# A change to a kernel

A Trainium2 kernel in raw Bass. Each change is traced through the code before it is run; then its result is given, and at the end why.

## The inputs

The reference program's inputs, by name, type and shape:

~~~text
L0_attn_x: float32 [8, 1024, 256]
L0_attn_Wq: float32 [256, 256]
L0_attn_Wk: float32 [256, 256]
L0_attn_Wv: float32 [256, 256]
L0_attn_Wo: float32 [256, 256]
L0_attn_Wa: float32 [256, 16]
L0_attn_ba: float32 [16]
L0_attn_Wb: float32 [256, 16]
L0_attn_bb: float32 [16]
L0_attn_Wgd: float32 [256, 128]
L0_attn_Wgu: float32 [128, 256]
L0_attn_rms_w: float32 [16, 16]
L0_attn_qcw: float32 [256, 4]
L0_attn_qcb: float32 [256]
L0_attn_kcw: float32 [256, 4]
L0_attn_kcb: float32 [256]
L0_attn_vcw: float32 [256, 4]
L0_attn_vcb: float32 [256]
L0_ffn_gate_w: float32 [256, 8]
L0_ffn_w1: float32 [8, 256, 512]
L0_ffn_b1: float32 [8, 512]
L0_ffn_ln1_g: float32 [8, 512]
L0_ffn_ln1_b: float32 [8, 512]
L0_ffn_w2: float32 [8, 512, 256]
L0_ffn_b2: float32 [8, 256]
L0_ffn_ln_g: float32 [256]
L0_ffn_ln_b: float32 [256]
~~~

## The kernel

This version passes the check below. Parts that the changes do not touch are left out, as marked.

~~~python
from contextlib import ExitStack
import concourse.bass as bass
from concourse import mybir
F32 = mybir.dt.float32
F16 = mybir.dt.float16
I32 = mybir.dt.int32
ALU = mybir.AluOpType
ACT = mybir.ActivationFunctionType
AX = mybir.AxisListType.X
P = 128
B, T, D = 8, 1024, 256
H, DH = 16, 16
E, HID = 8, 512
TB = 128
NB = T // TB
KC = D // P
MC = HID // P
TAPS = 4
HALO = TAPS - 1
GRP = 3 * KC
HB = B // 2
HT = HB * TB
NG = NB * B
NTOK = NG * P
ROWS = 512
TILES = 2 * NTOK // ROWS + E - 1
SLOTS = TILES * ROWS
XW = D + 1
BIG = 32768.0
RING = 4
FRING = 8
UNITS = 2 * GRP + 2 + 2 + 4
STORED = UNITS - 2
CH = 4
NCH = TB // CH
PAIRS = CH * (CH - 1) // 2
PAIRD = PAIRS + CH
QG = 2
NQ = NCH // QG
POOL_TAPS = 3
QRING = 4
STEPS = 12
Q_UNITS = {49: 1, 50: 2, 53: 3, 58: 4, 61: 5, 62: 6, 64: 7, 66: 8, 68: 9, 70: 10, 71: 11, 76: 12, 80: 13, 82: 14, 83: 15, 84: 16,
     114: 17, 119: 18, 121: 19, 123: 20, 125: 21, 126: 22, 128: 23, 130: 24, 132: 25, 137: 26, 140: 27, 142: 28, 144: 29,
     146: 30, 147: 31, 148: 32}
Q_SCATTER = 44
Q_HALVES = {0: 45, 1: 46, 2: 48, 14: 49, 15: 50, 16: 51, 17: 52, 18: 53, 19: 54, 20: 55, 21: 56, 22: 57, 23: 58, 24: 59, 25: 61, 26:
     62, 27: 64, 40: 65, 41: 66, 42: 67, 43: 68, 44: 69, 45: 71, 46: 72, 47: 73, 48: 74, 49: 75, 50: 76, 51: 77, 52: 78, 53:
     80, 65: 81, 66: 82, 67: 83, 68: 84, 69: 85, 70: 86, 71: 87, 72: 88, 73: 89, 74: 90, 75: 91, 76: 92, 77: 93}
Q_NORM = 113
Q_TILES = {0: 95, 1: 96, 18: 97, 19: 98, 21: 99, 23: 100, 25: 101, 27: 102, 29: 103, 31: 104, 32: 105, 34: 106, 36: 107, 38: 108,
     40: 109, 42: 110, 44: 111, 45: 112, 62: 113}
Q_LAST = {0: 115, 1: 116, 3: 117, 6: 118, 8: 119, 11: 120, 13: 121, 16: 122, 18: 123, 21: 124, 23: 125, 26: 126, 28: 127, 30: 128}
LN_EPS = 1e-5
RMS_EPS = 1e-6
NORM_MIN = 1e-12
MAGIC = float(0x5F3759DF)
def bass_delta_moe(nc, x, wqkv, cw, wab, wgd, wgu, wo, gate, w1, w2, b2, rows, cols, out):
    ctx = ExitStack()
    with ctx:
        def sb(name, shape, dt=F32):
            return ctx.enter_context(nc.sbuf_tensor(name, shape, dt))
        def ps(name, shape, dt=F32):
            return ctx.enter_context(nc.psum_tensor(name, shape, dt))
        def sem(name):
            return ctx.enter_context(nc.semaphore(name))
        def dram(name, shape, dt=F32):
            return nc.dram_tensor(name, shape, dt, kind="Internal").ap()
        qkv_dram = dram("qkv_scratch", (NB, 3, B, H * DH, TB))
        ab_dram = dram("ab_scratch", (NB, 2, B, H, TB))
        o_dram = dram("o_scratch", (NB, B, H * DH, TB))
        gate_dram = dram("gate_scratch", (NB, KC, P, B * TB))
        xn_dram = dram("xn_scratch", (NG, P, D))
        xh_dram = dram("xh_scratch", (NG, P, D))
        xs_dram = dram("xs_scratch", (SLOTS, XW))
        ys_dram = dram("ys_scratch", (SLOTS, D))
        z_dram = dram("z_scratch", (NG, P, D))
        ecol_dram = dram("ecol_scratch", (E, P, 2 * MC))
        b1_dram = dram("b1_scratch", (E, HID))
        brow_dram = dram("brow_scratch", (E, 2, HID + D), F16)
# ... lines 81 to 90 left out
        WPW = KC * TAPS * 3 * D
        wp_flat = sb("wp", [P, 2 * WPW], F16)
# ... lines 93 to 99 left out
        wo_sb = sb("wo_sb", [P, KC, D])
# ... lines 101 to 103 left out
        rows_sb = sb("rows_sb", [P, 2, D])
        NCOL = cols.shape[1]
# ... lines 106 to 109 left out
        ECOL = 3 * MC
# ... lines 111 to 116 left out
        x_in = row_flat[:, 0:RING * D].rearrange("p (r d) -> p r d", r=RING)
        xn_row = row_flat[:, RING * D:2 * RING * D].rearrange("p (r d) -> p r d", r=RING)
        rowpair = row_flat[:, :].rearrange("p (r a w) -> p r a w", r=RING, a=2)
        xhl = sb("xhl", [P, RING, 2 * D], F16)
# ... lines 121 to 124 left out
        xT_flat = sb("xT", [P, 2 * 2 * KC * B * (HALO + TB)], F16)
# ... lines 126 to 130 left out
        o_out = sb("o_out", [P, DH, TB])
        prod_q = sb("prod_q", [P, QRING, QG * CH * DH * DH])
        q_flat = prod_q[:, :, :].rearrange("p h x -> p (h x)")
        og_parts = q_flat[:, 0:4 * HT].rearrange("p (n c) -> p n c", n=4)
        og = wp_flat[:, 2 * KC * B * TB:4 * KC * B * TB].bitcast(F32).rearrange("p (k c) -> p k c", k=KC)
        shifted = og_parts[:, 0, :].rearrange("p (g e) -> p g e", e=E)
        expd = og_parts[:, 1, :].rearrange("p (g e) -> p g e", e=E)
        tot = og_parts[:, 2, :].rearrange("p (e g) -> p e g", e=E)
# ... lines 139 to 163 left out
        CSQ = CH * DH * DH
# ... lines 165 to 178 left out
        HG = NG // 4
# ... lines 180 to 185 left out
        XTW = 2 * 2 * KC * ROWS
# ... lines 187 to 197 left out
        act_sb = passing[:, 2 * HID:2 * HID + 2 * MC * 2 * P].rearrange("p (a m t) -> p a m t", a=2, m=MC)
        y_sb = row_flat[:, 0:4 * D].rearrange("p (u c d) -> p u c d", u=2, c=2)
        fstat = sb("fstat", [P, RING, 6])
        s_sb = xT_flat[:, 0:4 * D].bitcast(F32).rearrange("p (a d) -> p a d", a=2)
        oT_v = wp_flat[:, 0:2 * KC * B * TB].bitcast(F32).rearrange("p (g b t) -> p g b t", g=KC, b=B)
        x_ps = ps("x_ps", [P, 2, HT], F16)
        h_ps = ps("h_ps", [P, 2, HT])
# ... lines 205 to 211 left out
        def unit_ps(i):
            return h_ps[:, i, :] if i < 2 else t_ps[:, 2 * (i - 2):2 * (i - 1), :].rearrange("p a b -> p (a b)")
        xtr_ps = x_ps[:, 0, :].rearrange("p (h k t) -> p h k t", h=2, k=KC)
        so_ps = (y_ps[:, 0, :], h_ps[:, 0, 0:D])
# ... lines 216 to 221 left out
        gmax gexp dgate sel_ready pre_full ddisp pos_ready et_ready
        pair_in0 pair_in1 pair_in2 pair_in3 pair_w scat0 scat1 scat2 scat3
        xe_in0 xe_in1 w1_e0 w1_e1 w2_e0 w2_e1 x_tr x_ev wt_done h_full sq_done var_done r_done t_done t_tr g_done y_full y_ev y_out0 y_out1
        fx_in0 fx_in1 fx_in2 fx_in3 fx_in4 fx_in5 fx_in6 fx_in7 ga0 ga1 ga2 ga3 ga4 ga5 ga6 ga7 fsum fneg fctr fsum2 fvar frstd z_norm fmul z_ready z_silu
        z_out0 z_out1 z_out2 z_out3
        og_in oT_in og_done s_full s_free ax_in0 ax_in1 ax_in2 ax_in3 a_mul res_done out0 out1 out2 out3""".split()
        s = {n: sem(n) for n in names}
        def ring(name, n=RING):
            return [s[f"{name}{i}"] for i in range(n)]
        x_in_s, xn_out_s, xh_out_s, stage_out_s = ring("x_in"), ring("xn_out"), ring("xh_out"), ring("stage_out")
        pair_in_s, scat_s, fx_in_s, ga_s = ring("pair_in"), ring("scat"), ring("fx_in", FRING), ring("ga", FRING)
        z_out_s, ax_in_s, out_s = ring("z_out"), ring("ax_in"), ring("out")
        w1_raw_s, w1_out_s = ring("w1_raw", 4), ring("w1_out", 2)
        xe_in_s, w1_e_s, w2_e_s, y_out_s = ring("xe_in", 2), ring("w1_e", 2), ring("w2_e", 2), ring("y_out", 2)
        N_CONST = 10
        N_IN = 9
        N_STORE = NB * STORED
        def stage_index(tau, w):
            return tau * STORED + (w if w < 2 * GRP else w - 2)
# ... lines 241 to 251 left out
        wtap_v = qg[:, :, :, :].rearrange("p n i c -> p (n i c)")[:, 0:3 * D]
        def f_in(g):
            return (x_in, xn_row)[g % FRING // RING][:, g % RING, :]
        block = ctx.enter_context(nc.Block())
        def tile_of(dram_, n):
            tau, b = n // B, n % B
            return dram_[b, tau * TB:(tau + 1) * TB, :]
        @block.sync
        def _(sp):
            sp.dma_start(cols_sb[:, :], cols).then_inc(s["w_in"], 16)
            for n in range(RING):
                sp.dma_start(x_in[:, n, :], tile_of(x, n)).then_inc(x_in_s[n], 16)
            sp.dma_start(taps_b, cw.rearrange("(o k) c -> o k c", o=1).broadcast_to([P, TAPS, 3 * D])).then_inc(s["w_in"], 16)
            sp.dma_start(wqkv_raw, wqkv.rearrange("(k p) c -> p k c", p=P)).then_inc(s["w_in"], 16)
# ... lines 266 to 268 left out
            sp.dma_start(wgu_sb[:, :], wgu).then_inc(s["w_in"], 16)
            sp.dma_start(wo_sb[:, :, :], wo.rearrange("(k p) c -> p k c", p=P)).then_inc(s["w_in"], 16)
            sp.dma_start(rows_sb[:, :, :], rows.rearrange("(o r) d -> o r d", o=1).broadcast_to([P, 2, D])).then_inc(s["w_in"], 16)
            def w1_load(e):
                for k in range(KC):
                    r = (e % 2) * KC + k
                    sp.dma_start(w1_raw[:, r, :], w1[e, k * P:(k + 1) * P, :]).then_inc(w1_raw_s[r], 16)
            def w1_store(e):
                sp.wait_ge(s["w1_split"], e + 1)
                sp.dma_start(w1_dram[e], w1_parts[:, e % 2, :, :, :].rearrange("p h k c -> p (h k c)")).then_inc(w1_out_s[e % 2], 16)
                if e + 2 < E:
                    w1_load(e + 2)
# ... lines 281 to 287 left out
            def row_step(n):
                sl = n % RING
                sp.wait_ge(s["xn_ready"], n + 1)
                if n + RING < NG:
                    sp.dma_start(x_in[:, sl, :], tile_of(x, n + RING)).then_inc(x_in_s[sl], 16)
                sp.dma_start(xn_dram[n], xn_row[:, sl, :]).then_inc(xn_out_s[sl], 16)
                sp.wait_ge(s["xlo_ready"], n + 1)
                sp.dma_start(xh_dram[n], xhl[:, sl, :].bitcast(F32)).then_inc(xh_out_s[sl], 16)
            def unit_store(tau, w):
                if 2 * GRP <= w < 2 * GRP + 2:
# ... lines 298 to 315 left out
            def stage_total(slot, upto):
                n = 0
                for i in range(slot, upto, RING):
                    w = i % STORED
                    n += 32 if 2 * GRP <= w < 2 * GRP + 2 else 16
                return n
            def load_heads(tau):
                for sl in range(RING):
                    sp.wait_ge(stage_out_s[sl], stage_total(sl, tau * STORED + 2 * GRP + 2))
                if tau >= 1:
                    sp.wait_ge(s["heads_free"], tau)
                for src, dst in ((1, 0), (0, 1), (2, 2)):
                    sp.dma_start(kqv[:, dst, :, :].rearrange("p d t -> p (d t)"),
                                 qkv_dram[tau, src].rearrange("b (h d) t -> (b h) (d t)", h=H)).then_inc(s["heads_in"], 16)
                for which, dst in ((0, decay[:, :]), (1, beta[:, :])):
                    sp.dma_start(dst, ab_dram[tau, which].rearrange("b h t -> (b h) t")).then_inc(s["heads_in"], 16)
            def store_o(tau):
                sp.wait_ge(s["o_ready"], tau + 1)
                sp.dma_start(o_dram[tau].rearrange("b (h j) t -> (b h) (j t)", h=H),
                             o_out[:, :, :].rearrange("p j t -> p (j t)")).then_inc(s["o_out"], 16)
# ... lines 336 to 372 left out
            def pair_load(g):
                sl = g % RING
                if g >= RING:
                    sp.wait_ge(scat_s[sl], g // RING * 32)
                for a in range(2):
                    sp.dma_start(rowpair[:, sl, a, 0:D], xh_dram[g]).then_inc(pair_in_s[sl], 16)
# ... lines 379 to 392 left out
            def load_rows(k):
                sl = k % 2
                if k >= 2:
                    sp.wait_ge(s["x_tr"], 2 * (k - 1))
                    sp.wait_ge(s["wt_done"], k - 1)
                sp.dma_start(x_e[:, sl, :, :], xs_dram.rearrange("(k c p) w -> k p c w", c=MC, p=P)[k]).then_inc(xe_in_s[sl], 16)
# ... lines 399 to 414 left out
            def store_y(u):
                sp.wait_ge(s["y_ev"], 2 * u + 2)
                sp.dma_start(ys_view[u], y_sb[:, u % 2, :, :]).then_inc(y_out_s[u % 2], 16)
# ... lines 418 to 439 left out
            def xn_load(g):
                if g >= FRING:
                    sp.wait_ge(s["z_silu"], g - FRING + 1)
                sp.dma_start(f_in(g), xn_dram[g]).then_inc(fx_in_s[g % FRING], 16)
            for r in range(2):
                sp.wait_ge(y_out_s[r], TILES * 16)
            for g in range(FRING):
                xn_load(g)
            for g in range(NG):
                if g == 6:
                    store_o(5)
                if g == 16:
                    load_heads(7)
                if g == 56:
                    store_o(6)
                sp.wait_ge(s["z_silu"], g + 1)
                sp.dma_start(z_dram[g], xhl[:, g % RING, :].bitcast(F32)).then_inc(z_out_s[g % RING], 16)
                if g + FRING < NG:
                    xn_load(g + FRING)
            for sl in range(RING):
                sp.wait_ge(z_out_s[sl], NG // RING * 16)
            def res_load(g):
                sl = g % RING
                if g >= RING:
                    sp.wait_ge(s["res_done"], g - RING + 1)
                sp.dma_start(x_in[:, sl, :], tile_of(x, g)).then_inc(ax_in_s[sl], 16)
                sp.dma_start(xn_row[:, sl, :], z_dram[g]).then_inc(ax_in_s[sl], 16)
            for g in range(RING):
                res_load(g)
            for tau in range(NB):
                if tau > 0:
                    sp.wait_ge(s["s_full"], tau * B)
                sp.dma_start(og[:, :, :], gate_dram[tau].rearrange("g p t -> p g t")).then_inc(s["og_in"], 16)
                if tau == NB - 1:
                    store_o(tau)
                sp.wait_ge(s["o_out"], (tau + 1) * 16)
                if tau > 0:
                    sp.wait_ge(s["og_done"], tau * 2)
                for g in range(KC):
                    sp.dma_start(oT_v[:, g, :, :], o_dram[tau].rearrange("b (g c) t -> g c b t", g=KC)[g]).then_inc(s["oT_in"], 16)
                for b in range(B):
                    n = tau * B + b
                    sp.wait_ge(s["res_done"], n + 1)
                    sp.dma_start(tile_of(out, n), xhl[:, n % RING, :].bitcast(F32)).then_inc(out_s[n % RING], 16)
                    if n + RING < NG:
                        res_load(n + RING)
            for sl in range(RING):
                sp.wait_ge(out_s[sl], NG // RING * 16)
        @block.tensor
        def _(pe):
            def split3(out_, w_hi, w_lo, x_hi, x_lo, n, of):
                parts = ((w_hi, x_hi), (w_hi, x_lo), (w_lo, x_hi))
                for i, (a_, b_) in enumerate(parts):
                    last = nc.tensor.matmul(out_, a_, b_, start=(n == 0 and i == 0), stop=(n == of - 1 and i == 2))
                return last
# ... lines 495 to 498 left out
            def transposes(n):
                sl = n % RING
                pe.wait_ge(s["xlo_ready"], n + 1)
                if n >= 1:
                    pe.wait_ge(s["tr_free"], n)
                for h in range(2):
                    for k in range(KC):
                        last = nc.tensor.transpose(xtr_ps[:, h, k, :], xhl[:, sl, h * D + k * P:h * D + (k + 1) * P], ident16[:, :])
                last.then_inc(s["tr_full"], 1)
            def xpart(tau, h, k, half):
                return xT[:, tau % 2, h, k, half * HB:(half + 1) * HB, HALO:]
            def unit(tau, w):
# ... lines 511 to 538 left out
            def queries(upto):
                while nq[0] < upto:
                    q = nq[0]
                    src = prod_q[:, q % QRING, :].rearrange("p (k i x) -> p k i x", k=QG, i=DH)
                    pe.wait_ge(s["pq_full"], QG * (q + 1))
                    if q > 0:
                        pe.wait_ge(s["q_free"], q)
                    for i in range(DH):
                        last = nc.tensor.matmul(q_ps[:, 0:QG * DH * CH].rearrange("p (k x) -> p k x", k=QG), ident[:, :], src[:, :, i, :], start=i == 0, stop=i == DH - 1)
                    last.then_inc(s["q_full"], 1)
                    nq[0] = q + 1
# ... lines 550 to 576 left out
            def rows_in(k, j):
                sl = k % 2
                pe.wait_ge(xe_in_s[sl], 16 * (k // 2 + 1))
                if k == 0 and j == 0:
                    pe.wait_ge(s["tr_free"], NG)
                else:
                    pe.wait_ge(s["x_ev"], 2 * k + j)
                for h in range(2):
                    for c in range(MC):
                        last = nc.tensor.transpose(x_ps[:, h, c * P:(c + 1) * P],
                                                   x_e16[:, sl, c, h * D + j * P:h * D + (j + 1) * P], ident16[:, :])
                last.then_inc(s["x_tr"], 1)
            def hidden(u):
# ... lines 590 to 594 left out
                for c in range(2):
# ... lines 596 to 598 left out
                    for j in range(KC):
                        for i, (h, wh) in enumerate(((0, 0), (0, 1), (1, 0))):
                            nc.tensor.matmul(h_ps[:, c, :], xt_e[:, sl, j, h, r], w1_sb[:, sl, wh, j, :],
                                             start=j == 0 and i == 0, stop=False)
                    nc.tensor.matmul(h_ps[:, c, :], ones16[:, :], brow1[:, sl, :], start=False, stop=True).then_inc(s["h_full"], 1)
            def turn(u):
                if u >= 1:
                    pe.wait_ge(s["g_done"], MC * u)
                for c in range(2):
                    pe.wait_ge(s["t_done"], 2 * u + c + 1)
                    for m in range(MC):
                        last = nc.tensor.transpose(t_ps[:, m, c * P:(c + 1) * P], t_sb[:, c, m * P:(m + 1) * P], ident[:, :])
                        if c == 1:
                            last.then_inc(s["t_tr"], 1)
                        elif m == MC - 1:
                            last.then_inc(s["t_tr"], 1)
            def expert_out(u):
                k = u // 2
# ... lines 617 to 621 left out
                for c in range(2):
                    for m in range(MC):
                        if c == 0:
                            pe.wait_ge(s["g_done"], MC * u + m + 1)
                        nc.tensor.matmul(y_ps[:, c, :], act_sb[:, u % 2, m, c * P:(c + 1) * P], w2_sb[:, sl, m, :],
                                         start=m == 0, stop=False)
                    nc.tensor.matmul(y_ps[:, c, :], ones16[:, :], brow2[:, sl, :], start=False, stop=True).then_inc(s["y_full"], 1)
            queries(Q_SCATTER)
            for j in range(KC):
# ... lines 631 to 641 left out
                    rows_in(u // 2 + 1, 1)
            pe.wait_ge(s["y_ev"], 4 * TILES)
            pe.wait_ge(s["tables_done"], 1)
            queries(Q_NORM)
            for n in range(NG):
                tau, b = n // B, n % B
                if b % HB == 0:
                    pe.wait_ge(s["og_done"], tau * 2 + b // HB + 1)
                if n >= 2:
                    pe.wait_ge(s["s_free"], n - 1)
                for g in range(KC):
                    last = nc.tensor.matmul(so_ps[n % 2], og[:, g, b * P:(b + 1) * P], wo_sb[:, g, :], start=g == 0, stop=g == KC - 1)
                last.then_inc(s["s_full"], 1)
                queries(Q_LAST.get(n, 0))
        @block.scalar
        def _(act):
            A = nc.scalar.activation
            act.wait_ge(s["const_ready"], N_CONST)
            act.wait_ge(s["w_in"], N_IN * 16)
            def stats(n):
                sl = n % RING
                act.wait_ge(x_in_s[sl], (n // RING + 1) * 16)
                if n >= RING:
                    act.wait_ge(s["xn_ready"], n - RING + 1)
                A(junk[:, :], x_in[:, sl, :], ACT.Identity, accum_out=stat[:, sl, 0:1]).then_inc(s["xsum"], 1)
                act.wait_ge(s["xsum"], n + 1)
                A(stat[:, sl, 1:2], stat[:, sl, 0:1], ACT.Copy, scale=-1.0 / D).then_inc(s["xneg"], 1)
                act.wait_ge(s["xneg"], n + 1)
                A(x_in[:, sl, :], x_in[:, sl, :], ACT.Identity, bias=stat[:, sl, 1:2]).then_inc(s["xctr"], 1)
                act.wait_ge(s["xctr"], n + 1)
                A(junk[:, :], x_in[:, sl, :], ACT.Square, accum_out=stat[:, sl, 2:3]).then_inc(s["xsq"], 1)
                act.wait_ge(s["xsq"], n + 1)
                A(stat[:, sl, 3:4], stat[:, sl, 2:3], ACT.Copy, scale=1.0 / D, bias=LN_EPS).then_inc(s["xstat"], 1)
            def norm(n):
                sl = n % RING
                act.wait_ge(s["xpow"], n + 1)
                if n >= RING:
                    act.wait_ge(xn_out_s[sl], n // RING * 16)
                    act.wait_ge(xh_out_s[sl], n // RING * 16)
                    act.wait_ge(s["tr_full"], n - RING + 1)
                A(xn_row[:, sl, :], x_in[:, sl, :], ACT.Copy, scale=stat[:, sl, 4:5]).then_inc(s["xn_ready"], 1)
                act.wait_ge(s["xn_ready"], n + 1)
                A(xhl[:, sl, 0:D], xn_row[:, sl, :], ACT.Copy).then_inc(s["xhi_ready"], 1)
            def columns(n):
                tau, b = n // B, n % B
                act.wait_ge(s["tr_full"], n + 1)
                if tau >= 2 and b == 0:
                    act.wait_ge(s["u_full"], (tau - 1) * UNITS - 4)
                    act.wait_ge(s["halo_done"], tau)
                A(xT[:, tau % 2, :, :, b, HALO:].rearrange("p h k t -> p (h k) t"),
                  xtr_ps[:, :, :, :].rearrange("p h k t -> p (h k) t"), ACT.Copy).then_inc(s["tr_free"], 1)
            def unit(tau, w):
                i = tau * UNITS + w
# ... lines 695 to 714 left out
            def stage_total(slot, upto):
                n = 0
                for i in range(slot, upto, RING):
                    w = i % STORED
                    n += 32 if 2 * GRP <= w < 2 * GRP + 2 else 16
                return n
            nq = [0]
            def takes(upto):
                while nq[0] < upto:
                    q = nq[0]
                    m = q % NQ
                    act.wait_ge(s["q_full"], q + 1)
                    act.wait_ge(s["chain"], STEPS * QG * (q + 1))
                    A(oj[:, m * QG:(m + 1) * QG, :, :].rearrange("p n j c -> p (n j c)"),
                      q_ps[:, 0:QG * DH * CH], ACT.Copy).then_inc(s["q_free"], 1)
                    nq[0] = q + 1
# ... lines 731 to 782 left out
            def gelu(u):
                k = u // 2
                sl = k % 2
                if u % 2 == 0:
                    act.wait_ge(w2_e_s[sl], 48 * (k // 2 + 1))
                if u >= 2:
                    act.wait_ge(s["y_full"], 2 * (u - 1))
                for m in range(MC):
                    act.wait_ge(s["t_tr"], 5 * u + (m // 2) * 2 + 3)
                    A(act_sb[:, u % 2, m, :], t_ps[:, m, :], ACT.Gelu, bias=ecol_sb[:, sl, 1, m:m + 1],
                      scale=ecol_sb[:, sl, 0, m:m + 1]).then_inc(s["g_done"], 1)
            def out_ev(u):
                k, hf = u // 2, u % 2
                if u >= 2:
                    act.wait_ge(y_out_s[u % 2], 16 * (u // 2))
                for c in range(2):
                    act.wait_ge(s["y_full"], 2 * u + 2)
                    A(y_sb[:, u % 2, c, :], y_ps[:, c, :], ACT.Copy, scale=w_slot[:, k % 2, 2 * hf + c:2 * hf + c + 1]).then_inc(s["y_ev"], 1)
            act.wait_ge(s["zero_out"], TILES * 16)
            act.wait_ge(s["brow_out"], 16)
# ... lines 803 to 806 left out
            for sl in range(RING):
                act.wait_ge(stage_out_s[sl], stage_total(sl, NB * STORED))
            takes(Q_SCATTER)
            rows_ev(0, (0, 1))
# ... lines 811 to 821 left out
            def fstats(g):
                sl = g % RING
                st = fstat[:, sl, :]
                act.wait_ge(ga_s[g % FRING], 32 * (g // FRING + 1))
                A(junk[:, :], f_in(g), ACT.Identity, accum_out=st[:, 0:1]).then_inc(s["fsum"], 1)
                act.wait_ge(s["fsum"], g + 1)
                A(st[:, 1:2], st[:, 0:1], ACT.Copy, scale=-1.0 / D).then_inc(s["fneg"], 1)
                act.wait_ge(s["fneg"], g + 1)
                A(f_in(g), f_in(g), ACT.Identity, bias=st[:, 1:2]).then_inc(s["fctr"], 1)
                act.wait_ge(s["fctr"], g + 1)
                A(junk[:, :], f_in(g), ACT.Square, accum_out=st[:, 2:3]).then_inc(s["fsum2"], 1)
                act.wait_ge(s["fsum2"], g + 1)
                A(st[:, 3:4], st[:, 2:3], ACT.Copy, scale=1.0 / D, bias=LN_EPS).then_inc(s["fvar"], 1)
            def fscale(g):
                sl = g % RING
                act.wait_ge(s["frstd"], g + 1)
                A(f_in(g), f_in(g), ACT.Copy, scale=fstat[:, sl, 4:5]).then_inc(s["z_norm"], 1)
            def fsilu(g):
                sl = g % RING
                act.wait_ge(s["z_ready"], g + 1)
                if g >= RING:
                    act.wait_ge(z_out_s[sl], g // RING * 16)
                A(xhl[:, sl, :].bitcast(F32), f_in(g), ACT.Silu).then_inc(s["z_silu"], 1)
            for i in range(NG + 2):
                if i < NG:
                    fstats(i)
                if 1 <= i < NG + 1:
                    fscale(i - 1)
                if i >= 2:
                    fsilu(i - 2)
                takes(Q_TILES.get(i, 0))
            takes(Q_NORM)
            for n in range(NG):
                act.wait_ge(s["s_full"], n + 1)
                if n >= 2:
                    act.wait_ge(s["a_mul"], n - 1)
                A(s_sb[:, n % 2, :], so_ps[n % 2], ACT.Copy).then_inc(s["s_free"], 1)
                takes(Q_LAST.get(n, 0))
        @block.gpsimd
        def _(pool):
            G = nc.gpsimd
# ... lines 863 to 878 left out
            n = 0
            def split(hi, lo, full):
                nonlocal n
                G.tensor_copy(hi, full).then_inc(s["wsplit"], 1)
                pool.wait_ge(s["wsplit"], n + 1)
                G.tensor_tensor(lo, full, hi, ALU.subtract).then_inc(s["wsplit"], 1)
                n += 2
            def halo(tau):
                par = tau % 2
                if tau > 0:
                    pool.wait_ge(s["tr_free"], tau * B)
                if tau >= 2:
                    pool.wait_ge(s["u_full"], (tau - 1) * UNITS - 4)
                G.tensor_copy(xT[:, par, :, :, :, 0:HALO].rearrange("p h k b t -> p (h k b) t"),
                              xT[:, 1 - par, :, :, :, TB:].rearrange("p h k b t -> p (h k b) t")).then_inc(s["halo_done"], 1)
            def rstd_of(n):
                sl = n % RING
                pool.wait_ge(s["xstat"], n + 1)
                G.tensor_tensor(stat[:, sl, 4:5], stat[:, sl, 3:4], minus_half[:, 0:1], ALU.pow).then_inc(s["xpow"], 1)
            def low(n):
                sl = n % RING
                pool.wait_ge(s["xhi_ready"], n + 1)
                G.tensor_tensor(xhl[:, sl, D:2 * D], xn_row[:, sl, :], xhl[:, sl, 0:D], ALU.subtract).then_inc(s["xlo_ready"], 1)
# ... lines 902 to 965 left out
            for q in range(4 * TILES):
                c = slice(q % 8, q % 8 + 1)
                pool.wait_ge(s["sq_done"], q + 1)
                if q >= 8:
                    pool.wait_ge(s["t_done"], q - 7)
                G.tensor_scalar(svar[:, c], ssq[:, c], 1.0 / HID, LN_EPS, ALU.mult, ALU.add).then_inc(s["var_done"], 1)
                pool.wait_ge(s["var_done"], q + 1)
                G.tensor_tensor(srstd[:, c], svar[:, c], minus_half[:, 0:1], ALU.pow).then_inc(s["r_done"], 1)
            for q in range(2):
                pool.wait_ge(y_out_s[q], TILES * 16)
            def gather(g, a):
                sl = g % FRING
                if a == 0:
                    pool.wait_ge(fx_in_s[sl], 16 * (g // FRING + 1))
                else:
                    pool.wait_ge(ga_s[sl], 32 * (g // FRING) + 16)
                G.indirect_dma_start(f_in(g), None, ys_dram, bass.IndirectOffsetOnAxis(posi[:, a, g:g + 1], 0),
                                     compute_op=ALU.add).then_inc(ga_s[sl], 16)
            def frstd(g):
                sl = g % RING
                pool.wait_ge(s["fvar"], g + 1)
                G.tensor_tensor(fstat[:, sl, 4:5], fstat[:, sl, 3:4], minus_half[:, 0:1], ALU.pow).then_inc(s["frstd"], 1)
            def affine(g):
                sl = g % RING
                pool.wait_ge(s["z_norm"], g + 1)
                G.tensor_tensor(f_in(g), f_in(g), rows_sb[:, 0, :], ALU.mult).then_inc(s["fmul"], 1)
                pool.wait_ge(s["fmul"], g + 1)
                G.tensor_tensor(f_in(g), f_in(g), rows_sb[:, 1, :], ALU.add).then_inc(s["z_ready"], 1)
            for g in range(5):
                gather(g, 0)
            for g in range(4):
                gather(g, 1)
            for i in range(NG + 1):
                if i < NG:
                    frstd(i)
                if i >= 1:
                    affine(i - 1)
                if 4 <= i + 3 < NG:
                    gather(i + 3, 1)
                if 5 <= i + 4 < NG:
                    gather(i + 4, 0)
            for n in range(NG):
                tau, b = n // B, n % B
                sl = n % RING
                if b == 0:
                    pool.wait_ge(s["og_in"], 16 * (tau + 1))
                    pool.wait_ge(s["oT_in"], 32 * (tau + 1))
                    for half in range(2):
                        r = slice(half * HT, (half + 1) * HT)
                        G.tensor_tensor(og[:, :, r], og[:, :, r],
                                        oT_v[:, :, half * HB:(half + 1) * HB, :].rearrange("p g b t -> p g (b t)"), ALU.mult).then_inc(s["og_done"], 1)
                pool.wait_ge(ax_in_s[sl], 32 * (n // RING + 1))
                pool.wait_ge(s["s_free"], n + 1)
                G.tensor_tensor(xn_row[:, sl, :], xn_row[:, sl, :], s_sb[:, n % 2, :], ALU.mult).then_inc(s["a_mul"], 1)
                pool.wait_ge(s["a_mul"], n + 1)
                if n >= RING:
                    pool.wait_ge(out_s[sl], n // RING * 16)
                G.tensor_tensor(xhl[:, sl, :].bitcast(F32), xn_row[:, sl, :], x_in[:, sl, :], ALU.add).then_inc(s["res_done"], 1)
        @block.vector
        def _(dve):
            V = nc.vector
            d = [0]
            def setup(ins):
                ins.then_inc(s["dsetup"], 1)
                d[0] += 1
                dve.wait_ge(s["dsetup"], d[0])
# ... lines 1032 to 1069 left out
            def go(ins):
                ins.then_inc(s["dgate"], 1)
                gn[0] += 1
                dve.wait_ge(s["dgate"], gn[0])
            def last_of(ap, n):
                shape = list(ap.shape) + [n]
                return ap.rearrange("p a (b o) -> p a b o", o=1).broadcast_to(shape) if len(ap.shape) == 3 else \
                    ap.rearrange("p (a o) -> p a o", o=1).broadcast_to(shape)
# ... lines 1078 to 1097 left out
            def flat(ap):
                return ap.rearrange("p a b -> p (a b)")
            def dispatch():
# ... lines 1101 to 1108 left out
                NT = NTOK // ROWS
# ... lines 1110 to 1136 left out
            def pre(ins):
                ins.then_inc(s["prepared"], 1)
                pn[0] += 1
                return pn[0]
            def pre_done(k_):
                dve.wait_ge(s["prepared"], k_)
            def sum_rows(buf, rows_, cols_, out_):
                r = rows_
                while r > 1:
                    r //= 2
                    lo = buf[:, 0:r * cols_]
                    k_ = pre(V.tensor_tensor(out_ if r == 1 else lo, lo, buf[:, r * cols_:2 * r * cols_], ALU.add))
                    pre_done(k_)
            def newton(r_, sq_, x_):
                pre_done(pre(V.tensor_scalar(r_.bitcast(I32), x_.bitcast(I32), -0.5, MAGIC, ALU.mult, ALU.add)))
                for _ in range(3):
                    pre_done(pre(V.scalar_tensor_tensor(out=sq_, in0=r_, scalar=-0.5, in1=r_, op0=ALU.mult, op1=ALU.mult)))
                    pre_done(pre(V.tensor_tensor(sq_, sq_, x_, ALU.mult)))
                    pre_done(pre(V.scalar_tensor_tensor(out=r_, in0=sq_, scalar=1.5, in1=r_, op0=ALU.add, op1=ALU.mult)))
            def bc_mid(ap, n):
                return ap.rearrange("p a (o b) -> p a o b", o=1).broadcast_to([P, ap.shape[1], n, ap.shape[2]])
# ... lines 1158 to 1209 left out
                def over_d(ap):
                    return ap.rearrange("p (o n) c -> p o n c", o=1).broadcast_to([P, DH, NCH, CH])
# ... lines 1212 to 1231 left out
            def step(ins):
                ins.then_inc(s["chain"], 1)
                cn[0] += 1
                return cn[0]
            def chain_done(k_):
                dve.wait_ge(s["chain"], k_)
            HJ = DH // 2
            CJI = [P, HJ, CH, DH]
            JIC = [P, HJ, DH, CH]
            def half(ap, h):
                n_ = ap.shape[-1] // 2
                return ap[:, h * n_:(h + 1) * n_]
# ... lines 1244 to 1250 left out
            def w_prod(n, h):
                chain_done(at_s[h])
                at_w[h] = step(V.tensor_tensor(pw[h], bc_mid(st[h], CH),
                                               wu[:, n, :, 0:DH].rearrange("p (o c) i -> p o c i", o=1).broadcast_to(CJI), ALU.mult))
            def w_sum(n, h):
                chain_done(at_w[h])
                at_v[h] = step(V.tensor_reduce(vh[h], pw[h], AX, ALU.add))
            def u_of(n, h):
                chain_done(at_v[h])
                at_u[h] = step(V.tensor_tensor(uj[:, n, h * HJ:(h + 1) * HJ, :],
                                               wu[:, n, :, DH + h * HJ:DH + (h + 1) * HJ].rearrange("p c j -> p j c"), vh[h], ALU.subtract))
            def ku_prod(n, h):
                chain_done(at_u[h])
                at_o[h] = step(V.tensor_tensor(po[h], kg[:, n, :, :].rearrange("p (o i) c -> p o i c", o=1).broadcast_to(JIC),
                                               bc_mid(uj[:, n, h * HJ:(h + 1) * HJ, :], DH), ALU.mult))
            def ku_sum(n, h):
                chain_done(at_o[h])
                at_d[h] = step(V.tensor_reduce(dl[h], po[h], AX, ALU.add))
            def next_state(n, h):
                chain_done(at_d[h])
                dve.wait_ge(s["pq_full"], at_q[0])
                at_s[h] = step(V.scalar_tensor_tensor(out=st[h], in0=st[h], scalar=gq[:, n, CH - 1:CH], in1=dl[h],
                                                      op0=ALU.mult, op1=ALU.add))
            def q_prod(tau, n):
                c = tau * NCH + n
                g, k = c // QG, c % QG
                chain_done(max(at_s[0], at_s[1]))
                if k == 0 and g >= QRING:
                    dve.wait_ge(s["q_full"], g - QRING + 1)
                dst = prod_q[:, g % QRING, k * CSQ:(k + 1) * CSQ].rearrange("p (i j c) -> p i j c", i=DH, j=DH)
                V.tensor_tensor(dst, last_of(state.rearrange("p j i -> p i j"), CH),
                                qg[:, n, :, :].rearrange("p i (o c) -> p i o c", o=1).broadcast_to([P, DH, DH, CH]),
                                ALU.mult).then_inc(s["pq_full"], 1)
                at_q[0] = c + 1
            def second_half(n, part):
                if part == 0:
                    ku_prod(n, 1)
                elif part == 1:
                    ku_sum(n, 1)
                else:
                    next_state(n, 1)
# ... lines 1292 to 1352 left out
def kernel(**inputs):
# ... lines 1354 to 1358 left out
    def by_partition(v, chunks):
        return v.reshape(chunks, P).T
# ... lines 1361 to 1377 left out
    for name, v in arrays.items():
        v = np.ascontiguousarray(v)
        maps[f"in_{name}"] = v
        args.append(nc.dram_tensor(f"in_{name}", v.shape, mybir.dt.from_np(v.dtype), kind="ExternalInput").ap())
    out = nc.dram_tensor("out_0", f["x"].shape, F32, kind="ExternalOutput").ap()
# ... lines 1383 to 1386 left out
~~~

## The check

Each version is built for the chip and then run in the instruction-level simulator with its race detector on. The run must end, and the outputs must be finite and agree with the reference within bounds. A version can fail by a data race, a semaphore race, a deadlock, NaN or inf, wrong values, a read of memory that it has not written, or a refusal by the build. The simulator fills memory that was never written with NaN and refuses most reads of bytes that still belong to an earlier tile.

## Change 1, to the kernel above

~~~diff
--- before.py
+++ after.py
@@ -47,10 +47,13 @@
 Q_HALVES = {0: 45, 1: 46, 2: 48, 14: 49, 15: 50, 16: 51, 17: 52, 18: 53, 19: 54, 20: 55, 21: 56, 22: 57, 23: 58, 24: 59, 25: 61, 26:
      62, 27: 64, 40: 65, 41: 66, 42: 67, 43: 68, 44: 69, 45: 71, 46: 72, 47: 73, 48: 74, 49: 75, 50: 76, 51: 77, 52: 78, 53:
      80, 65: 81, 66: 82, 67: 83, 68: 84, 69: 85, 70: 86, 71: 87, 72: 88, 73: 89, 74: 90, 75: 91, 76: 92, 77: 93}
-Q_NORM = 113
-Q_TILES = {0: 95, 1: 96, 18: 97, 19: 98, 21: 99, 23: 100, 25: 101, 27: 102, 29: 103, 31: 104, 32: 105, 34: 106, 36: 107, 38: 108,
-     40: 109, 42: 110, 44: 111, 45: 112, 62: 113}
-Q_LAST = {0: 115, 1: 116, 3: 117, 6: 118, 8: 119, 11: 120, 13: 121, 16: 122, 18: 123, 21: 124, 23: 125, 26: 126, 28: 127, 30: 128}
+Q_LAST = {0: 96, 12: 97, 14: 98, 15: 99, 16: 100, 18: 101, 19: 102, 21: 103, 22: 104, 23: 105, 25: 106, 26: 107, 27: 108, 29: 109,
+     30: 110, 31: 111, 32: 112, 45: 113, 46: 114, 47: 115, 49: 116, 50: 117, 51: 118, 53: 119, 54: 120, 55: 128}
+Q_TILES = {1: 96, 13: 97, 14: 98, 16: 99, 17: 100, 18: 101, 20: 102, 21: 103, 22: 104, 24: 105, 25: 106, 27: 107, 28: 108, 29: 109,
+     31: 110, 32: 111, 33: 112, 45: 113, 47: 114, 48: 115, 49: 116, 51: 117, 52: 118, 53: 119, 55: 120, 56: 121, 57: 122, 59:
+     123, 60: 124, 61: 125, 63: 126, 64: 127}
+G_STORE5, G_HEADS7, G_STORE6 = 4, 11, 36
+KEPT = NG - B
 LN_EPS = 1e-5
 RMS_EPS = 1e-6
 NORM_MIN = 1e-12
@@ -74,7 +77,6 @@
         xh_dram = dram("xh_scratch", (NG, P, D))
         xs_dram = dram("xs_scratch", (SLOTS, XW))
         ys_dram = dram("ys_scratch", (SLOTS, D))
-        z_dram = dram("z_scratch", (NG, P, D))
         ecol_dram = dram("ecol_scratch", (E, P, 2 * MC))
         b1_dram = dram("b1_scratch", (E, HID))
         brow_dram = dram("brow_scratch", (E, 2, HID + D), F16)
@@ -132,7 +134,7 @@
         prod_q = sb("prod_q", [P, QRING, QG * CH * DH * DH])
         q_flat = prod_q[:, :, :].rearrange("p h x -> p (h x)")
         og_parts = q_flat[:, 0:4 * HT].rearrange("p (n c) -> p n c", n=4)
-        og = wp_flat[:, 2 * KC * B * TB:4 * KC * B * TB].bitcast(F32).rearrange("p (k c) -> p k c", k=KC)
+        og = wp_flat[:, 2 * KC * B * TB:6 * KC * B * TB].bitcast(F32).rearrange("p (a k c) -> p a k c", a=2, k=KC)
         shifted = og_parts[:, 0, :].rearrange("p (g e) -> p g e", e=E)
         expd = og_parts[:, 1, :].rearrange("p (g e) -> p g e", e=E)
         tot = og_parts[:, 2, :].rearrange("p (e g) -> p e g", e=E)
@@ -198,7 +200,8 @@
         act_sb = passing[:, 2 * HID:2 * HID + 2 * MC * 2 * P].rearrange("p (a m t) -> p a m t", a=2, m=MC)
         y_sb = row_flat[:, 0:4 * D].rearrange("p (u c d) -> p u c d", u=2, c=2)
         fstat = sb("fstat", [P, RING, 6])
-        s_sb = xT_flat[:, 0:4 * D].bitcast(F32).rearrange("p (a d) -> p a d", a=2)
+        last = xT_flat[:, 0:2 * 16 * D].bitcast(F32).rearrange("p (r d) -> p r d", d=D)
+        s_sb, residual, z_kept = last[:, 0:RING, :], last[:, RING:2 * RING, :], last[:, 2 * RING:2 * RING + B, :]
         oT_v = wp_flat[:, 0:2 * KC * B * TB].bitcast(F32).rearrange("p (g b t) -> p g b t", g=KC, b=B)
         x_ps = ps("x_ps", [P, 2, HT], F16)
         h_ps = ps("h_ps", [P, 2, HT])
@@ -222,15 +225,14 @@
         gmax gexp dgate sel_ready pre_full ddisp pos_ready et_ready
         pair_in0 pair_in1 pair_in2 pair_in3 pair_w scat0 scat1 scat2 scat3
         xe_in0 xe_in1 w1_e0 w1_e1 w2_e0 w2_e1 x_tr x_ev wt_done h_full sq_done var_done r_done t_done t_tr g_done y_full y_ev y_out0 y_out1
-        fx_in0 fx_in1 fx_in2 fx_in3 fx_in4 fx_in5 fx_in6 fx_in7 ga0 ga1 ga2 ga3 ga4 ga5 ga6 ga7 fsum fneg fctr fsum2 fvar frstd z_norm fmul z_ready z_silu
-        z_out0 z_out1 z_out2 z_out3
+        fx_in0 fx_in1 fx_in2 fx_in3 fx_in4 fx_in5 fx_in6 fx_in7 ga0 ga1 ga2 ga3 ga4 ga5 ga6 ga7 fsum fneg fctr fsum2 fvar frstd fmul z_ready z_silu
         og_in oT_in og_done s_full s_free ax_in0 ax_in1 ax_in2 ax_in3 a_mul res_done out0 out1 out2 out3""".split()
         s = {n: sem(n) for n in names}
         def ring(name, n=RING):
             return [s[f"{name}{i}"] for i in range(n)]
         x_in_s, xn_out_s, xh_out_s, stage_out_s = ring("x_in"), ring("xn_out"), ring("xh_out"), ring("stage_out")
         pair_in_s, scat_s, fx_in_s, ga_s = ring("pair_in"), ring("scat"), ring("fx_in", FRING), ring("ga", FRING)
-        z_out_s, ax_in_s, out_s = ring("z_out"), ring("ax_in"), ring("out")
+        ax_in_s, out_s = ring("ax_in"), ring("out")
         w1_raw_s, w1_out_s = ring("w1_raw", 4), ring("w1_out", 2)
         xe_in_s, w1_e_s, w2_e_s, y_out_s = ring("xe_in", 2), ring("w1_e", 2), ring("w2_e", 2), ring("y_out", 2)
         N_CONST = 10
@@ -252,6 +254,10 @@
         wtap_v = qg[:, :, :, :].rearrange("p n i c -> p (n i c)")[:, 0:3 * D]
         def f_in(g):
             return (x_in, xn_row)[g % FRING // RING][:, g % RING, :]
+        def z_of(g):
+            return xhl[:, g % RING, :].bitcast(F32) if g < KEPT else z_kept[:, g - KEPT, :]
+        def residual_of(g):
+            return residual[:, g % RING, :] if g < KEPT else f_in(g)
         block = ctx.enter_context(nc.Block())
         def tile_of(dram_, n):
             tau, b = n // B, n % B
@@ -441,48 +447,58 @@
                 if g >= FRING:
                     sp.wait_ge(s["z_silu"], g - FRING + 1)
                 sp.dma_start(f_in(g), xn_dram[g]).then_inc(fx_in_s[g % FRING], 16)
+            def res_load(g):
+                if g < KEPT:
+                    if g >= RING:
+                        sp.wait_ge(s["res_done"], g - RING + 1)
+                    sp.dma_start(residual_of(g), tile_of(x, g)).then_inc(ax_in_s[g % RING], 16)
+                else:
+                    sp.wait_ge(s["z_silu"], g + 1)
+                    sp.dma_start(residual_of(g), tile_of(x, g)).then_inc(fx_in_s[g % FRING], 16)
+            def out_store(g):
+                sp.wait_ge(s["res_done"], g + 1)
+                sp.dma_start(tile_of(out, g), z_of(g)).then_inc(out_s[g % RING], 16)
+            def og_load(tau):
+                if tau >= 2:
+                    sp.wait_ge(s["s_full"], (tau - 1) * B)
+                sp.dma_start(og[:, tau % 2, :, :], gate_dram[tau].rearrange("g p t -> p g t")).then_inc(s["og_in"], 16)
+            def oT_load(tau):
+                sp.wait_ge(s["o_out"], (tau + 1) * 16)
+                sp.wait_ge(s["og_done"], tau * 2)
+                for g in range(KC):
+                    sp.dma_start(oT_v[:, g, :, :], o_dram[tau].rearrange("b (g c) t -> g c b t", g=KC)[g]).then_inc(s["oT_in"], 16)
             for r in range(2):
                 sp.wait_ge(y_out_s[r], TILES * 16)
             for g in range(FRING):
                 xn_load(g)
+            oT_load(0)
+            og_load(0)
+            for g in range(RING):
+                res_load(g)
+            og_load(1)
             for g in range(NG):
-                if g == 6:
-                    store_o(5)
-                if g == 16:
-                    load_heads(7)
-                if g == 56:
-                    store_o(6)
-                sp.wait_ge(s["z_silu"], g + 1)
-                sp.dma_start(z_dram[g], xhl[:, g % RING, :].bitcast(F32)).then_inc(z_out_s[g % RING], 16)
                 if g + FRING < NG:
                     xn_load(g + FRING)
-            for sl in range(RING):
-                sp.wait_ge(z_out_s[sl], NG // RING * 16)
-            def res_load(g):
-                sl = g % RING
-                if g >= RING:
-                    sp.wait_ge(s["res_done"], g - RING + 1)
-                sp.dma_start(x_in[:, sl, :], tile_of(x, g)).then_inc(ax_in_s[sl], 16)
-                sp.dma_start(xn_row[:, sl, :], z_dram[g]).then_inc(ax_in_s[sl], 16)
-            for g in range(RING):
-                res_load(g)
-            for tau in range(NB):
-                if tau > 0:
-                    sp.wait_ge(s["s_full"], tau * B)
-                sp.dma_start(og[:, :, :], gate_dram[tau].rearrange("g p t -> p g t")).then_inc(s["og_in"], 16)
-                if tau == NB - 1:
-                    store_o(tau)
-                sp.wait_ge(s["o_out"], (tau + 1) * 16)
-                if tau > 0:
-                    sp.wait_ge(s["og_done"], tau * 2)
-                for g in range(KC):
-                    sp.dma_start(oT_v[:, g, :, :], o_dram[tau].rearrange("b (g c) t -> g c b t", g=KC)[g]).then_inc(s["oT_in"], 16)
-                for b in range(B):
-                    n = tau * B + b
-                    sp.wait_ge(s["res_done"], n + 1)
-                    sp.dma_start(tile_of(out, n), xhl[:, n % RING, :].bitcast(F32)).then_inc(out_s[n % RING], 16)
-                    if n + RING < NG:
-                        res_load(n + RING)
+                if 3 <= g < KEPT + 3:
+                    out_store(g - 3)
+                    if g + 1 < KEPT:
+                        res_load(g + 1)
+                if g % B == HB and g // B + 1 < NB - 1:
+                    oT_load(g // B + 1)
+                if g % B == 2 and 2 <= g // B + 1 < NB:
+                    og_load(g // B + 1)
+                if g == G_STORE5:
+                    store_o(5)
+                if g == G_HEADS7:
+                    load_heads(7)
+                if g == G_STORE6:
+                    store_o(6)
+                if g >= KEPT:
+                    res_load(g)
+            store_o(NB - 1)
+            oT_load(NB - 1)
+            for g in range(KEPT, NG):
+                out_store(g)
             for sl in range(RING):
                 sp.wait_ge(out_s[sl], NG // RING * 16)
         @block.tensor
@@ -642,7 +658,6 @@
                     rows_in(u // 2 + 1, 1)
             pe.wait_ge(s["y_ev"], 4 * TILES)
             pe.wait_ge(s["tables_done"], 1)
-            queries(Q_NORM)
             for n in range(NG):
                 tau, b = n // B, n % B
                 if b % HB == 0:
@@ -650,7 +665,7 @@
                 if n >= 2:
                     pe.wait_ge(s["s_free"], n - 1)
                 for g in range(KC):
-                    last = nc.tensor.matmul(so_ps[n % 2], og[:, g, b * P:(b + 1) * P], wo_sb[:, g, :], start=g == 0, stop=g == KC - 1)
+                    last = nc.tensor.matmul(so_ps[n % 2], og[:, tau % 2, g, b * P:(b + 1) * P], wo_sb[:, g, :], start=g == 0, stop=g == KC - 1)
                 last.then_inc(s["s_full"], 1)
                 queries(Q_LAST.get(n, 0))
         @block.scalar
@@ -832,31 +847,27 @@
                 A(junk[:, :], f_in(g), ACT.Square, accum_out=st[:, 2:3]).then_inc(s["fsum2"], 1)
                 act.wait_ge(s["fsum2"], g + 1)
                 A(st[:, 3:4], st[:, 2:3], ACT.Copy, scale=1.0 / D, bias=LN_EPS).then_inc(s["fvar"], 1)
-            def fscale(g):
-                sl = g % RING
-                act.wait_ge(s["frstd"], g + 1)
-                A(f_in(g), f_in(g), ACT.Copy, scale=fstat[:, sl, 4:5]).then_inc(s["z_norm"], 1)
             def fsilu(g):
-                sl = g % RING
                 act.wait_ge(s["z_ready"], g + 1)
-                if g >= RING:
-                    act.wait_ge(z_out_s[sl], g // RING * 16)
-                A(xhl[:, sl, :].bitcast(F32), f_in(g), ACT.Silu).then_inc(s["z_silu"], 1)
-            for i in range(NG + 2):
+                if RING <= g < KEPT:
+                    act.wait_ge(out_s[g % RING], g // RING * 16)
+                A(z_of(g), f_in(g), ACT.Silu).then_inc(s["z_silu"], 1)
+            def attention_ev(n):
+                act.wait_ge(s["s_full"], n + 1)
+                if n >= RING:
+                    act.wait_ge(s["a_mul"], n - RING + 1)
+                A(s_sb[:, n % RING, :], so_ps[n % 2], ACT.Copy).then_inc(s["s_free"], 1)
+            for i in range(NG + 1):
                 if i < NG:
                     fstats(i)
-                if 1 <= i < NG + 1:
-                    fscale(i - 1)
-                if i >= 2:
-                    fsilu(i - 2)
+                if i >= 1:
+                    fsilu(i - 1)
+                if 2 <= i < KEPT + 2:
+                    attention_ev(i - 2)
                 takes(Q_TILES.get(i, 0))
-            takes(Q_NORM)
-            for n in range(NG):
-                act.wait_ge(s["s_full"], n + 1)
-                if n >= 2:
-                    act.wait_ge(s["a_mul"], n - 1)
-                A(s_sb[:, n % 2, :], so_ps[n % 2], ACT.Copy).then_inc(s["s_free"], 1)
-                takes(Q_LAST.get(n, 0))
+            takes(NB * NQ)
+            for n in range(KEPT, NG):
+                attention_ev(n)
         @block.gpsimd
         def _(pool):
             G = nc.gpsimd
@@ -987,40 +998,48 @@
                 G.tensor_tensor(fstat[:, sl, 4:5], fstat[:, sl, 3:4], minus_half[:, 0:1], ALU.pow).then_inc(s["frstd"], 1)
             def affine(g):
                 sl = g % RING
-                pool.wait_ge(s["z_norm"], g + 1)
-                G.tensor_tensor(f_in(g), f_in(g), rows_sb[:, 0, :], ALU.mult).then_inc(s["fmul"], 1)
+                pool.wait_ge(s["frstd"], g + 1)
+                G.scalar_tensor_tensor(out=f_in(g), in0=f_in(g), scalar=fstat[:, sl, 4:5], in1=rows_sb[:, 0, :],
+                                       op0=ALU.mult, op1=ALU.mult).then_inc(s["fmul"], 1)
                 pool.wait_ge(s["fmul"], g + 1)
                 G.tensor_tensor(f_in(g), f_in(g), rows_sb[:, 1, :], ALU.add).then_inc(s["z_ready"], 1)
+            def gated(tau, half):
+                pool.wait_ge(s["og_in"], 16 * (tau + 1))
+                pool.wait_ge(s["oT_in"], 32 * (tau + 1))
+                r = slice(half * HT, (half + 1) * HT)
+                G.tensor_tensor(og[:, tau % 2, :, r], og[:, tau % 2, :, r],
+                                oT_v[:, :, half * HB:(half + 1) * HB, :].rearrange("p g b t -> p g (b t)"), ALU.mult).then_inc(s["og_done"], 1)
+            def product(n):
+                pool.wait_ge(s["z_silu"], n + 1)
+                pool.wait_ge(s["s_free"], n + 1)
+                G.tensor_tensor(z_of(n), z_of(n), s_sb[:, n % RING, :], ALU.mult).then_inc(s["a_mul"], 1)
+                pool.wait_ge(s["a_mul"], n + 1)
+                if n < KEPT:
+                    pool.wait_ge(ax_in_s[n % RING], 16 * (n // RING + 1))
+                else:
+                    pool.wait_ge(fx_in_s[n % FRING], 16 * (NG // FRING + 1))
+                G.tensor_tensor(z_of(n), z_of(n), residual_of(n), ALU.add).then_inc(s["res_done"], 1)
             for g in range(5):
                 gather(g, 0)
             for g in range(4):
                 gather(g, 1)
-            for i in range(NG + 1):
-                if i < NG:
-                    frstd(i)
-                if i >= 1:
-                    affine(i - 1)
+            for half in range(2):
+                gated(0, half)
+            for i in range(NG):
+                frstd(i)
                 if 4 <= i + 3 < NG:
                     gather(i + 3, 1)
+                affine(i)
                 if 5 <= i + 4 < NG:
                     gather(i + 4, 0)
-            for n in range(NG):
-                tau, b = n // B, n % B
-                sl = n % RING
-                if b == 0:
-                    pool.wait_ge(s["og_in"], 16 * (tau + 1))
-                    pool.wait_ge(s["oT_in"], 32 * (tau + 1))
-                    for half in range(2):
-                        r = slice(half * HT, (half + 1) * HT)
-                        G.tensor_tensor(og[:, :, r], og[:, :, r],
-                                        oT_v[:, :, half * HB:(half + 1) * HB, :].rearrange("p g b t -> p g (b t)"), ALU.mult).then_inc(s["og_done"], 1)
-                pool.wait_ge(ax_in_s[sl], 32 * (n // RING + 1))
-                pool.wait_ge(s["s_free"], n + 1)
-                G.tensor_tensor(xn_row[:, sl, :], xn_row[:, sl, :], s_sb[:, n % 2, :], ALU.mult).then_inc(s["a_mul"], 1)
-                pool.wait_ge(s["a_mul"], n + 1)
-                if n >= RING:
-                    pool.wait_ge(out_s[sl], n // RING * 16)
-                G.tensor_tensor(xhl[:, sl, :].bitcast(F32), xn_row[:, sl, :], x_in[:, sl, :], ALU.add).then_inc(s["res_done"], 1)
+                if i % HB == HB - 1 and B <= i + 1 < KEPT:
+                    gated((i + 1) // B, (i + 1) // HB % 2)
+                if 3 <= i < KEPT + 3:
+                    product(i - 3)
+            for half in range(2):
+                gated(NB - 1, half)
+            for n in range(KEPT, NG):
+                product(n)
         @block.vector
         def _(dve):
             V = nc.vector
~~~

### Trace

1. Hunks in order.
   - Constants: `Q_NORM` goes, `Q_TILES` and `Q_LAST` are renumbered, and `G_STORE5, G_HEADS7, G_STORE6 = 4, 11, 36` and `KEPT = 56` arrive.
   - `z_dram`, `z_out*` and `z_norm` go.
   - `og` gains two slots in `wp_flat`. `s_sb`, `residual` and `z_kept` lie in `xT_flat`.
   - `z_of` and `residual_of` choose buffers.
   - SP: new `res_load`, `out_store`, `og_load`, `oT_load` and one merged loop over `og_in`, `oT_in`, `fx_in*`, `ax_in*`, `out*`.
   - PE: `queries(Q_NORM)` goes, and `og[:, tau % 2]` is read.
   - ACT: `fscale` goes and `attention_ev` is interleaved.
   - Pool: `affine` takes the scale, and `gated` and `product` move into the normalisation loop.

2. Space. KC*B*TB is 2*8*128 = 2048. `oT_v` takes f16 elements 0 to 4096 and `og` 4096 to 12288. `wp_flat` holds 2*WPW = 2*6144 = 12288, so the end is exact. `xT_flat` holds 2*2*2*8*131 = 8384, and `last` takes 8192. Rows 0-3 are `s_sb`, 4-7 `residual`, 8-15 `z_kept`. What else aliases these in the expert phase is left out. The SP writes come after `sp.wait_ge(y_out_s[r], TILES * 16)`, which follows every expert's evacuation, and therefore its PE reads.

3. Query pacing. There are NB*NQ = 8*16 = 128 queries. Does ACT ever take a query that PE can issue only after a later ACT step? At i=13, `takes(97)` needs PE past n=12. That needs `s_free` 11, which is attention_ev(10) at i=12. At i=45, 113 needs n=45, so `s_free` 44, from attention_ev(43), earlier in the same i. At i=53, 119 needs n=53 and `s_free` 52, from attention_ev(50) at i=52. At i=56, 121 needs n=55 and `s_free` 54, met at i=54. No cycle appears there; `takes(NB * NQ)` ends the sequence before `attention_ev(56)`.

4. Does Pool feed PE in time? `gated(1, 0)` runs at i=7 and `gated(1, 1)` at i=11, while PE needs them for n=8 and n=12. At i=47 `gated(6, 0)` needs `oT_load(6)`, issued at g=44, and `og_load(6)`, issued at g=42. SP at g=44 needs `z_silu` 45 and `res_done` 42, which is `product(41)` at Pool i=44. The last, `gated(7, half)`, follows the loop and needs `store_o(7)`, hence 128 takes; PE issues those after n=55 without needing tau 7. Store 5 at g=4 needs takes through 96, done at ACT i=1. Store 6 at g=36 needs 112, done at i=33. `load_heads(7)` at g=11 depends on `heads_free`, whose increment is left out; nothing printed makes it circular.

5. Output ring. `fsilu(g)` for 4 <= g < 56 waits `out_s` for g-4, stored by SP at g-1. That store waits `product(g-4)` at Pool i=g-1, which needs `s_free` g-3, from attention_ev(g-4) at ACT i=g-2. `fsilu(g)` is at i=g+1, so this closes. Slot `s_sb` n%4 is reused after `a_mul` n-3, which is product n-4. The two `so_ps` halves are guarded by `pe.wait_ge(s["s_free"], n - 1)`.

6. The kept tiles. For g=56, `res_load` overwrites `f_in(g)` after `z_silu` 57, so after its last reader. `fx_in_s` has had 8 loads, 128, and the ninth gives 144; `product` waits 16*(64//8+1) = 144. The ninth increment cannot reach an earlier wait on that slot, since it is issued only after `z_silu` for the eighth tile. Residual loads 0 to 3 and 4 to 55 each wait on the matching `res_done`.

7. Pool operands: `scalar_tensor_tensor` reads SBUF only, with a [P, 1] scalar. The Trainium skill does not say whether this opcode is offered on that engine; its PSUM ban is not touched. `frstd` for tile g precedes it through `pool.wait_ge(s["frstd"], g + 1)`.

8. The `og_in` counter. The old SP loop issued the load for tau only after `sp.wait_ge(s["s_full"], tau * B)`. PE cannot raise that without the previous `og_done`, hence after Pool's previous `og_in` wait. So one such load was outstanding at a time. The new prologue reads `oT_load(0)`, `og_load(0)`, four `res_load`, `og_load(1)`. Inside `og_load`, `if tau >= 2` skips the wait for both. `res_load(0..3)` skips its wait because `g >= RING` is false. Does anything hold load 1 until load 0 has landed or been waited for?

9. Following it: between the two DMAs SP executes no wait at all. The waits ahead of them, `y_out_s`, `o_out` and `og_done >= 0`, do not concern load 0's completion. Both DMAs post to the same `s["og_in"]`, 16 each. Pool in `gated(0, 0)` waits `pool.wait_ge(s["og_in"], 16 * (tau + 1))`, that is 16. Final value is 32. The 16 can be composed of increments from either load, or of parts of both.

10. Is a same-queue order available? The Trainium skill's DMA page, on why a DMA increments by 16, says the engines finish independently and that two DMAs in flight on one semaphore let a wait pass before the earlier one has landed. It asks for one semaphore per in-flight slot. Both loads come from SP, which therefore does not order their completion. The companion wait, `oT_in >= 32`, covers two other DMAs. The intervening gathers wait on `fx_in_s` and `ga_s`. Nothing else covers load 0 before Pool reads `og[:, 0]`.

11. Consequence: the wait for 16 can be met by load 1's increments, and the Pool multiply may read slot 0 while load 0 still writes it. This structure exists on every schedule; whether bytes are stale depends on timing. The other counter pairs differ: `oT_load(1)` waits `og_done` 2, so the first `oT_in` wait is past. `og_load(2)` at g=10 follows `out_store(7)`, so `product(7)` at Pool i=10, after `gated(1, 0)` at i=7 passed its wait for 32. Only the first pair overlaps.

12. Weighing. The ring pacing, the query order, the space and the kept tiles close on printed lines. Hidden aliasing and the Pool opcode stay open without evidence of fault. The one certain defect is the two unordered `og_in` loads, a semaphore wait that different increments can meet. A data race on `og[:, 0]` is its shadow and the second possibility. The forecast is a semaphore race.

Verdict before the run: it fails with a semaphore race (chance of passing: 14 in 100).

### Result

The version was refused by the build.

~~~text
ValueError: I-21082: Engine Pool is invalid for TensorScalarPtr instruction. Must be DVE. A scalar_tensor_tensor runs only on the Vector engine (DVE), and the compiler refuses the program. Use nc.vector.scalar_tensor_tensor
  line 1402, in kernel: bass_delta_moe(nc, *args, out)
  line 871, in bass_delta_moe: @block.gpsimd
  line 1032, in _: affine(i)
  line 1002, in affine: G.scalar_tensor_tensor(out=f_in(g), in0=f_in(g), scalar=fstat[:, sl, 4:5], in1=rows_sb[:, 0, :],
~~~

## Trying a fix

I-21082 says that Pool cannot run `TensorScalarPtr`, and names `scalar_tensor_tensor` as a Vector-only form. Line 1032 calls `affine(i)`, and line 1002 is the `G.scalar_tensor_tensor` with which the change replaced the removed `fscale`. The repair must scale each row and multiply by `rows_sb` with Pool operations already in use: two `tensor_tensor` multiplies in the old order, the scale broadcast over `D`, with a completion wait between them. This keeps the ACT step removed. No other printed Pool call uses that operation.

The refusal precedes any run, so steps 8 to 11 still stand: `og_load(0)` and `og_load(1)` post 16 each to `og_in` unordered, while `gated(0, 0)` waits for 16. Load 1 must follow load 0's landing; a wait in `og_load` supplies that and keeps the prefetch.

~~~diff
--- before.py
+++ after.py
@@ -460,4 +460,5 @@
                 sp.dma_start(tile_of(out, g), z_of(g)).then_inc(out_s[g % RING], 16)
             def og_load(tau):
+                sp.wait_ge(s["og_in"], 16 * tau)
                 if tau >= 2:
                     sp.wait_ge(s["s_full"], (tau - 1) * B)
@@ -1000,7 +1001,8 @@
                 sl = g % RING
                 pool.wait_ge(s["frstd"], g + 1)
-                G.scalar_tensor_tensor(out=f_in(g), in0=f_in(g), scalar=fstat[:, sl, 4:5], in1=rows_sb[:, 0, :],
-                                       op0=ALU.mult, op1=ALU.mult).then_inc(s["fmul"], 1)
-                pool.wait_ge(s["fmul"], g + 1)
+                G.tensor_tensor(f_in(g), f_in(g), fstat[:, sl, 4:5].broadcast_to([P, D]), ALU.mult).then_inc(s["fmul"], 1)
+                pool.wait_ge(s["fmul"], 2 * g + 1)
+                G.tensor_tensor(f_in(g), f_in(g), rows_sb[:, 0, :], ALU.mult).then_inc(s["fmul"], 1)
+                pool.wait_ge(s["fmul"], 2 * g + 2)
                 G.tensor_tensor(f_in(g), f_in(g), rows_sb[:, 1, :], ALU.add).then_inc(s["z_ready"], 1)
             def gated(tau, half):
~~~

Both multiplies use Pool's accepted `tensor_tensor`. `fmul` rises twice per tile, to 128, and its waits are 2g+1 and 2g+2. Load 1 of `og_in` is now issued after 16 has arrived, so its increments are ordered after those that Pool counts; SP waits only for DMAs already issued, which adds no cycle. Space is unchanged. The remaining risk is aliasing in left-out lines of `wp_flat` and `xT_flat`, or a pacing fault that the refusal hid. Chance of passing: 77 in 100.

The patched version passed the check.

The run confirms that the program builds and is clean in the simulator; the patched version was not run on a chip. The patch cures the opcode fault. It gives up the fused multiply: Pool makes one more pass and one more wait per tile. No run tested the `og_in` hunk alone. "Load 1 must follow load 0's landing" is too strong: separate semaphores would also do. So is "The repair must scale each row and multiply by `rows_sb` with Pool operations already in use": keeping the scaling on ScalarE, as `fscale` did, would also avoid the refused operation, at the price of the ACT step. From tau 2 its wait is redundant.

## Why change 1 failed

The deciding rule comes from the build: `scalar_tensor_tensor` runs only on the Vector engine, so the call on Pool is refused whatever its shapes and semaphores. Before the change `fscale` applied the factor on ScalarE, and Pool used only `tensor_tensor` in `affine`. For `og_in`, an increment that a wait does not count is safe only if ordered after that wait or after the counted increments. The old `s_full` wait gave that order.

The trace in hindsight. Step 7 went wrong. It met the right line, left open whether the opcode is offered on that engine, and went on; step 12 then kept it open "without evidence of fault". In the printed code every other `scalar_tensor_tensor` is issued through `V`, in `newton` and `next_state`, while Pool's printed arithmetic uses `tensor_tensor`, `tensor_scalar` and `tensor_copy`. That pattern made the new call the least supported one, and a build refusal comes before any race.

Step 3 miscounted twice. `s_free` 52 comes from `attention_ev(51)` at i=53, and `s_free` 54 from `attention_ev(53)` at i=55. The first still comes before the `takes` of its own trip, and the second one trip before the `takes` that needs it, so no cycle follows.

The last sentence of step 6 is false for residual loads 0 to 3: in `res_load` the line `if g >= RING` skips the `res_done` wait for them, as step 8 says itself. They need no such wait, since no earlier load has used their slots.

The race on `og_in` in steps 8 to 11 was never shown by a run, because the failing version did not build. Its reasoning holds on the printed lines. The patched version does not have it: `og_load` first waits for `16 * tau`, so load 1 is issued after load 0 has landed.

To carry over. When a change gives an engine an operation that it did not issue before, check first that the operation is offered there. A use on that engine in the passing code shows that it is; the absence of one proves nothing, but leaves the question to be settled.
